# A change to a kernel

A Trainium2 kernel in raw Bass. Each change is traced through the code before it is run; then its result is given, and at the end why.

## The kernel

This version passes the check below. Parts that the changes do not touch are left out, as marked.

~~~python
from contextlib import ExitStack
import concourse.bass as bass
from concourse import mybir
P = 128
ALU = mybir.AluOpType
ACT = mybir.ActivationFunctionType
AX_X = mybir.AxisListType.X
F32 = mybir.dt.float32
F32R = mybir.dt.float32r
I16 = mybir.dt.int16
I32 = mybir.dt.int32
TILES = 25
PICKED = 8
FETCHED = TILES - PICKED
FOLD = 4
FOLD_BITS = 2
BANKS = 4
SLOTS = 5
PAIR = 2
CUT = 7
HALF = PICKED // 2
KEYS = 3
TURNS = 3
WIN = 112
NODE_P = 125
ROOM = 3
SUB = 4
EPS = 1e-5
CREDIT = SLOTS
def gnn_kernel(nc, x, src, dst, edge_attr, edge_w, edge_b, root_w, root_b, gamma, beta, pred_w, pred_b, out):
    N, D = x.shape
    E, F = edge_attr.shape
    L = edge_w.shape[0]
    FD = F * D
    GE = P * TILES
    G = E // GE
    BODIES = G // SLOTS
    PER = N // NODE_P
    CHUNKS = PER // SUB
    CN = NODE_P * SUB
    WINDOWS = -(-N // WIN)
    assert E == G * GE and G == BODIES * SLOTS and FD == P and D * (F + 1) <= 512
    assert N == NODE_P * PER and PER == CHUNKS * SUB and CHUNKS % SLOTS == 0 and CN <= 512
    FINE = -(-N // (P * FOLD))
    SELW = FINE * D
    assert SELW <= 512
    table = nc.dram_tensor("node_table", [N, D], F32, kind="Internal").ap()
    keys = nc.dram_tensor("edge_keys", [G * PICKED, P], I16, kind="Internal").ap()
    def parts(a, tail=""):
        v = a.rearrange(f"(g e) {tail} -> g e {tail}", g=G)
        return [w.rearrange(f"g (p j) {tail} -> g p j {tail}", p=P)
                for w in (v[:, 0:P * FETCHED], v[:, P * FETCHED:GE])]
# ... lines 53 to 56 left out
    with ExitStack() as ctx:
        def sb(name, shape, dt=F32):
            return ctx.enter_context(nc.sbuf_tensor(name, shape, dt))
        def ps(name, shape):
            return ctx.enter_context(nc.psum_tensor(name, shape, F32))
        def sem(name):
            return ctx.enter_context(nc.semaphore(name))
        idx = [sb(f"idx{u}", [P, FETCHED], I32) for u in range(SLOTS)]
        ea = [sb(f"ea{u}", [P, TILES, F]) for u in range(SLOTS)]
        xp = [sb(f"xp{i}", [P, TILES, D + FD]) for i in range(PAIR)]
# ... lines 67 to 70 left out
        xg = [sb(f"xg{u}", [P, TILES, D]) for u in range(SLOTS)]
# ... lines 72 to 79 left out
        nodes_raw, nodes_cut = (t[:].rearrange("p a b -> p (a b)")[:, 0:FOLD * SELW]
                                .rearrange("p (k f d) -> p k f d", k=FOLD, d=D) for t in xp)
        dst_rel = sb("dst_rel", [P, G, TILES])
        base_i = sb("base_i", [P, G], I32)
        far_i = sb("far_i", [P, 1], I32)
        scratch = xp[1][:].rearrange("p a b -> p (a b)")
        GP = G * PICKED
        assert PICKED == 2 * HALF and FOLD == 1 << FOLD_BITS and 3 * GP + PICKED * P // 2 <= TILES * (D + FD) and G <= P
        src_pick = scratch[:, 0:GP].bitcast(I32).rearrange("p (g j) -> p g j", g=G)
        src_int = scratch[:, GP:2 * GP].bitcast(I32).rearrange("p (g j) -> p g j", g=G)
        key_f = scratch[:, 2 * GP:3 * GP].rearrange("p (g j) -> p g j", g=G)
        key16 = scratch[0:G, 3 * GP:3 * GP + PICKED * P // 2].bitcast(I16).rearrange("q (c p) -> q c p", p=P)
        agg = sb("agg", [D, N + WIN])
        rows = sb("rows", [NODE_P, PER, D])
        x_nm = xp[0][0:NODE_P, :, :].rearrange("p a b -> p (a b)")[:, 0:PER * D].rearrange("p (m d) -> p m d", d=D)
        stage = [cut_room[0:NODE_P, 0, u * SUB * D:(u + 1) * SUB * D].rearrange("p (a b) -> p a b", b=D)
                 for u in range(SLOTS)]
# ... lines 97 to 111 left out
        low_id_i = sb("low_id_i", [P, FOLD], I32)
        col = sb("col", [P, P])
        row = sb("row", [P, 1])
        ident = sb("ident", [P, P])
        eps = sb("eps", [P, 1])
        z = sb("z", [WIN, D + FD])
        z_lower = sb("z_lower", [WIN, D + FD])
        zT = sb("zT", [P, WIN])
        zxT = sb("zxT", [D, WIN])
        low_p = col_i[:, 0:G].bitcast(F32)
        low_a = sb("low_a", [P, G])
# ... lines 123 to 131 left out
        bn_m = sb("bn_m", [D, 2])
        bn_d = sb("bn_d", [D, 1])
        bn_r = sb("bn_r", [D, 1])
        bn_a = sb("bn_a", [D, 1])
        bn_t = sb("bn_t", [D, 1])
        bn_b = sb("bn_b", [D, 1])
        bn_diag = sb("bn_diag", [D, 2 * D])
        far_idx = sb("far_idx", [P, TILES], I32)
        far_ea = sb("far_ea", [P, TILES, F])
        far_rel = sb("far_rel", [P, TILES])
        far_col = sb("far_col", [P, 1])
        far_col_i = sb("far_col_i", [P, 1], I32)
        bank = [ps(f"bank{i}", [P, 512]) for i in range(8)]
        p_z, p_agg = bank[0][0:WIN, 0:D + FD], bank[2][0:D, 0:WIN]
        p_parts = bank[0][0:WIN, 0:2 * (D + FD)]
        p_zT, p_zxT = bank[1][:, 0:WIN], bank[1][0:D, WIN:2 * WIN]
        p_sel = [bank[3 + i][:, 0:SELW] for i in range(BANKS)]
        p_t = [bank[i][0:NODE_P, 0:SUB * D].rearrange("p (m d) -> p m d", d=D) for i in range(TURNS)]
        p_norm = bank[6][0:NODE_P, 0:2 * D]
        p_r = [bank[i][0:D, 0:CN].rearrange("d (m p) -> d m p", m=SUB) for i in range(TURNS, 2 * TURNS)]
        s_const = sem("const_loaded")
        s_dst = sem("dst_loaded")
        s_iota = sem("iota_done")
        s_v = sem("vector_step")
        s_base = sem("base_step")
        s_baseT = sem("base_step_of_tensor")
        s_flag = sem("flag_ready")
        s_ident = sem("ident_ready")
        s_var = sem("variance_ready")
        s_std = sem("std_ready")
        s_rows = sem("rows_ready")
        s_table = sem("table_written")
        s_w = sem("weights_set")
        s_stats = sem("chunk_stats")
        s_bn = sem("norm_ready")
        s_first = sem("chunk_in_agg")
        s_stage = sem("chunk_staged")
# ... lines 169 to 174 left out
        s_node = sem("chunk_done")
        s_idx = [sem(f"edges_loaded{u}") for u in range(SLOTS)]
        s_gath = [sem(f"gathered{u}") for u in range(SLOTS)]
        s_src = sem("picked_sources_loaded")
        s_keyf = sem("keys_in_float")
        s_keyT = sem("keys_transposed")
        s_key16 = sem("keys_in_int16")
        s_keyd = sem("keys_written")
        s_key = [sem(f"keys_loaded{u}") for u in range(SLOTS)]
        s_nload = sem("nodes_loaded")
        s_tail = sem("tail_cleared")
        s_split = sem("upper_parts_ready")
        s_nodes = sem("nodes_split")
        s_dist = sem("distances_ready")
        s_low = sem("low_onehot_ready")
        s_pick = sem("tile_picked")
        s_taken = sem("pick_taken")
        s_xg = sem("picks_summed")
        s_xc = sem("rows_copied")
        s_hot = sem("onehot_ready")
        s_prod = sem("products_ready")
        s_seg = sem("segments_summed")
        s_cut = sem("products_cut")
        s_upper = sem("upper_parts_set")
        s_lower = sem("lower_parts_set")
        s_zl = sem("lower_sums_copied")
        s_z = sem("sums_joined")
        s_T = sem("sums_transposed")
        s_zT = sem("transposed_copied")
        s_mm = sem("messages_ready")
        s_add = sem("messages_added")
        s_x = sem("x_loaded")
        s_out = sem("output_written")
        s_mark = sem("wait_passed")
        s_fgo = sem("far_group_begun")
        s_fload = sem("far_edges_loaded")
        s_fgath = sem("far_gathered")
        s_fprod = sem("far_products_ready")
        s_fv = sem("far_vector_step")
        s_fhot = sem("far_onehot_ready")
# ... lines 215 to 221 left out
        def chunk_of(c):
            return agg[:, 0:N].rearrange("d (p m) -> d m p", m=PER)[:, bass.ds(c * SUB, SUB), :]
        def bodies(eng):
            yield 0, True, False
            with eng.Fori(1, BODIES - 1) as b:
                yield b, False, False
            yield BODIES - 1, False, True
        def node_chunks(eng, n0):
            with eng.Fori(0, CHUNKS // SLOTS) as cb:
                for u in range(SLOTS):
                    yield cb * SLOTS + u, u, n0 + cb * SLOTS + u
        def apart(eng):
            eng.sem_inc(s_mark, 1)
        FAR = WINDOWS - 1
        def farthest(eng):
            eng.wait_ge(s_flag, 1)
            return eng.value_load(far_i[0:1, 0:1], min_val=0, max_val=N)
        @block.sync
        def _(sp):
# ... lines 241 to 247 left out
            sp.dma_start(pw[:], pred_w).then_inc(s_const, 16)
            sp.dma_start(pb[:], pred_b[None, :].to_broadcast([NODE_P, D])).then_inc(s_const, 16)
            def write_table(layer):
                sp.wait_ge(s_rows, layer + 1)
                sp.dma_start(table.rearrange("(p m) d -> p m d", m=PER), rows[:]).then_inc(s_table, 16)
                sp.wait_ge(s_table, layer * 16 + 16)
                sp.wait_ge(s_tail, layer + 1)
                whole = N // P
                by_block = table[0:whole * P, :].rearrange("(m p) d -> p m d", p=P)
                for k in range(FOLD):
                    count = len(range(k, whole, FOLD))
                    sp.dma_start(nodes_raw[:, k, 0:count, :], by_block[:, k::FOLD, :]).then_inc(s_nload, 16)
                sp.dma_start(nodes_raw[0:N - whole * P, whole % FOLD, whole // FOLD, :],
                             table[whole * P:N, :]).then_inc(s_nload, 16)
            def load_far(layer):
                with sp.Fori(0, G) as g:
                    n = layer * G + g
                    sp.wait_ge(s_fgo, n + 1)
                    for cols, of_src, of_ea in ((cols_f, src_f, ea_f), (cols_p, src_p, ea_p)):
                        sp.dma_start(far_idx[:, cols], of_src[bass.ds(g, 1), :, :]
                                     .rearrange("g p j -> (g p) j")).then_inc(s_fload, 16)
                        sp.dma_start(far_ea[:, cols, :], of_ea[bass.ds(g, 1), :, :, :]
                                     .rearrange("g p j f -> (g p) j f")).then_inc(s_fload, 16)
            def load_edges(layer, b, u):
                sp.wait_ge(s_prod, layer * G + b * SLOTS + (u + 1))
                g = bass.ds(b * SLOTS + u, 1)
                sp.dma_start(idx[u][:], src_f[g, :, :].rearrange("g p j -> (g p) j")).then_inc(s_idx[u], 16)
                sp.dma_start(ea[u][:, cols_f, :], ea_f[g, :, :, :]
                             .rearrange("g p j f -> (g p) j f")).then_inc(s_idx[u], 16)
                sp.dma_start(ea[u][:, cols_p, :], ea_p[g, :, :, :]
                             .rearrange("g p j f -> (g p) j f")).then_inc(s_idx[u], 16)
            def load_keys(layer, b, u):
                sp.wait_ge(s_keyd, 16)
                sp.wait_ge(s_low, (layer * G + b * SLOTS) * 2 + (2 * u + 2 * CREDIT - 2))
                sp.dma_start(
                    key[u % KEYS][:].rearrange("p t e -> p (t e)"),
                    keys[bass.ds((b * SLOTS + u) * PICKED, PICKED), :].rearrange("(a t) e -> a (t e)", a=1)
                    .to_broadcast([P, PICKED * P])).then_inc(s_key[u], 16)
            AHEAD = 2
            def load_others(layer):
                for u in range(AHEAD, SLOTS):
                    load_keys(layer, 0, u)
                with sp.Fori(1, BODIES) as b:
                    for u in range(SLOTS):
                        load_edges(layer, b, u)
                        load_keys(layer, b, u)
                far = farthest(sp)
                with sp.If(far > WIN - 1):
                    load_far(layer)
                sp.sem_inc(s_mark, 1)
# ... lines 298 to 316 left out
        def _(pool):
# ... lines 318 to 321 left out
            def gather_far(layer):
                with pool.Fori(0, G) as g:
                    pool.wait_ge(s_fload, (layer * G + g) * 64 + 64)
                    apart(pool)
                    for j in range(TILES):
                        pool.indirect_dma_start(
                            out=xp[0][:, j, 0:D], out_offset=None, in_=table[:, :],
                            in_offset=bass.IndirectOffsetOnAxis(ap=far_idx[:, j:j + 1], axis=0),
                        ).then_inc(s_fgath, 16)
            def gather(layer):
                pool.wait_ge(s_table, layer * 16 + 16)
                apart(pool)
                with pool.Fori(0, BODIES) as b:
                    for u in range(SLOTS):
                        pool.wait_ge(s_idx[u], (layer * BODIES + b) * 48 + 48)
                        pool.wait_ge(s_seg, layer * G + b * SLOTS + (u + 1))
                        apart(pool)
                        for j in range(FETCHED):
                            pool.indirect_dma_start(
                                out=xg[u][:, j, :], out_offset=None, in_=table[:, :],
                                in_offset=bass.IndirectOffsetOnAxis(ap=idx[u][:, j:j + 1], axis=0),
                            ).then_inc(s_gath[u], 16)
                far = farthest(pool)
                with pool.If(far > WIN - 1):
                    gather_far(layer)
                pool.sem_inc(s_mark, 1)
# ... lines 348 to 351 left out
        def _(dve):
            steps = [0]
            def step(ins):
                steps[0] += 1
                ins.then_inc(s_v, 1)
                dve.wait_ge(s_v, steps[0])
            dve.sem_inc(s_xg, 1)
            dve.sem_inc(s_dist, 1)
            for _ in range(2 * CREDIT):
                dve.sem_inc(s_low, 1)
            for _ in range(PICKED):
                dve.sem_inc(s_taken, 1)
            def clear_tail():
                nc.vector.memset(nodes_raw[:, :, N // (P * FOLD):FINE, :], 0.0).then_inc(s_tail, 1)
            for _ in range(CREDIT):
                dve.sem_inc(s_prod, 1)
                dve.sem_inc(s_add, 1)
                dve.sem_inc(s_node, 1)
            dve.wait_ge(s_iota, 2 + FOLD)
            nc.vector.tensor_scalar(low_id[:], low_id_i[:], -1.0, None, ALU.mult)
            nc.vector.memset(one[:], 1.0)
            nc.vector.tensor_copy(col[:], col_i[:])
            nc.vector.memset(eps[:], EPS)
            nc.vector.memset(agg[:, N:N + WIN], 0.0)
            step(nc.vector.tensor_copy(row[:], row_i[:]))
            nc.vector.tensor_scalar(ident[:], col[:], row[:, 0:1], None, ALU.is_equal).then_inc(s_ident, 1)
            dve.wait_ge(s_x, 16)
            step(nc.vector.tensor_reduce(ln_m[:], x_nm, AX_X, ALU.add))
            step(nc.vector.tensor_scalar(ln_m[:], ln_m[:], 1.0 / D, None, ALU.mult))
            ln_mb = ln_m[:].unsqueeze(2).to_broadcast([NODE_P, PER, D])
            step(nc.vector.tensor_tensor(rows[:], x_nm, ln_mb, ALU.subtract))
            squares = (spread[0:NODE_P, :, :, :].rearrange("p a b c -> p (a b c)")[:, 0:PER * D]
                       .rearrange("p (m d) -> p m d", d=D))
            step(nc.vector.tensor_tensor(squares, rows[:], rows[:], ALU.mult))
            nc.vector.tensor_reduce(ln_v[:], squares, AX_X, ALU.add).then_inc(s_var, 1)
            dve.wait_ge(s_std, 1)
            step(nc.vector.reciprocal(ln_r[:], ln_v[:]))
            ln_rb = ln_r[:].unsqueeze(2).to_broadcast([NODE_P, PER, D])
            step(nc.vector.tensor_tensor(rows[:], rows[:], ln_rb, ALU.mult))
            clear_tail()
            nc.vector.tensor_scalar(rows[:], rows[:], 0.0, None, ALU.max).then_inc(s_rows, 1)
            dve.wait_ge(s_src, 16)
            step(nc.vector.tensor_scalar(src_int, src_pick, 7 + FOLD_BITS, None, ALU.logical_shift_right))
            step(nc.vector.tensor_copy(fine[:].rearrange("p (g j) -> p g j", g=G), src_int))
            step(nc.vector.tensor_scalar(src_int, src_pick, P * FOLD - 1, None, ALU.bitwise_and))
            nc.vector.tensor_copy(key_f, src_int).then_inc(s_keyf, 1)
            for c in range(PICKED):
                dve.wait_ge(s_keyT, c + 1)
                nc.vector.tensor_copy(key16[:, c, :], bank[c % 2][0:G, 0:P]).then_inc(s_key16, 1)
            dve.wait_ge(s_dst, 32)
            step(nc.vector.tensor_copy(dst_rel[:], dst_rel[:].bitcast(I32)))
# ... lines 403 to 405 left out
            dve.wait_ge(s_baseT, 1)
            step(nc.vector.tensor_reduce(low_c[:], bank[0][0:G, 0:P], AX_X, ALU.min))
            nc.vector.tensor_scalar(low_d[:], ident[0:G, 0:G], low_c[:], None, ALU.mult).then_inc(s_base, 1)
            dve.wait_ge(s_baseT, 2)
            nc.vector.tensor_copy(base_i[:], bank[1][:, 0:G])
            step(nc.vector.tensor_copy(low_a[:], bank[1][:, 0:G]))
            low_b = low_a[:].unsqueeze(2).to_broadcast([P, G, TILES])
            step(nc.vector.tensor_tensor(dst_rel[:], dst_rel[:], low_b, ALU.subtract))
            nc.vector.tensor_reduce(far_p[:], dst_rel[:].rearrange("p g j -> p (g j)"), AX_X,
                                    ALU.max).then_inc(s_base, 1)
            dve.wait_ge(s_baseT, 3)
            step(nc.vector.tensor_reduce(far_a[0:1, :], bank[0][0:1, 0:P], AX_X, ALU.max))
            nc.vector.tensor_copy(far_i[0:1, :], far_a[0:1, :]).then_inc(s_flag, 1)
            def set_weights(layer):
                nc.vector.tensor_copy(w_now[:], w_all[:, bass.ds(layer, 1), :].rearrange("p l o -> p (l o)"))
                nc.vector.tensor_copy(eb_now[:], eb_all[:, bass.ds(layer, 1), :].rearrange("p l o -> p (l o)"))
                nc.vector.tensor_copy(rw_now[:], rw_all[:, bass.ds(layer, 1), :].rearrange("p l o -> p (l o)")
                                      ).then_inc(s_w, 1)
            def root_sums(layer):
                for c, u, n in node_chunks(dve, layer * 2 * CHUNKS):
                    dve.wait_ge(s_root, n + (1 + CREDIT))
                    nc.vector.tensor_scalar(chunk_of(c), p_r[u % TURNS], rb_all[:, bass.ds(layer, 1)], None,
                                            ALU.add).then_inc(s_node, 1)
                dve.wait_ge(s_node, (layer * 2 + 1) * CHUNKS + CREDIT)
                apart(dve)
            def segments_far(layer):
                with dve.Fori(0, G) as g:
                    n = layer * G + g
                    done = n * (1 + 3 * FAR)
                    dve.sem_inc(s_fgo, 1)
                    nc.vector.tensor_copy(far_rel[:], dst_rel[:, bass.ds(g, 1), :].rearrange("p g j -> p (g j)"))
                    nc.vector.tensor_copy(far_col[:], low_a[:, bass.ds(g, 1)]).then_inc(s_fv, 1)
                    dve.wait_ge(s_fload, n * 64 + 64)
                    dve.wait_ge(s_fgath, n * (16 * TILES) + 16 * TILES)
                    products(xp[0], xp[0][:, :, 0:D], far_ea).then_inc(s_fprod, 1)
                    with dve.Fori(0, FAR) as w:
                        m = n * FAR + w
                        dve.wait_ge(s_fv, done + w * 3 + 1)
                        nc.vector.tensor_scalar(far_rel[:], far_rel[:], -float(WIN), None, ALU.add).then_inc(s_fv, 1)
                        nc.vector.tensor_scalar(far_col[:], far_col[:], float(WIN), float(N), ALU.add,
                                                ALU.min).then_inc(s_fv, 1)
                        dve.wait_ge(s_fv, done + w * 3 + 3)
                        onehots(hot[0], far_rel[:]).then_inc(s_fhot, 1)
                        nc.vector.tensor_copy(far_col_i[:], far_col[:]).then_inc(s_fv, 1)
                        dve.wait_ge(s_fv, done + w * 3 + 4)
                        apart(dve)
                        base = dve.value_load(far_col_i[0:1, 0:1], min_val=0, max_val=N)
                        here = agg[:, bass.ds(base, WIN)]
                        dve.wait_ge(s_fmm, m + 1)
                        nc.vector.tensor_tensor(here, here, p_agg, ALU.add).then_inc(s_fadd, 1)
                        dve.wait_ge(s_fadd, m + 1)
                        apart(dve)
            def onehots(buf, rel):
                return nc.vector.tensor_tensor(
                    buf[:], col[:, 0:WIN].unsqueeze(1).to_broadcast([P, TILES, WIN]),
                    rel.unsqueeze(2).to_broadcast([P, TILES, WIN]), ALU.is_equal)
            def products(buf, rows_of, features):
                xj = rows_of.unsqueeze(2).to_broadcast([P, TILES, F, D])
                ef = features[:].unsqueeze(3).to_broadcast([P, TILES, F, D])
                return nc.vector.tensor_tensor(
                    buf[:, :, D:D + FD].rearrange("p j (f d) -> p j f d", d=D), xj, ef, ALU.mult)
            def split_nodes(layer):
                dve.wait_ge(s_keyd, 16)
                dve.wait_ge(s_nload, (layer + 1) * (16 * (FOLD + 1)))
                nc.vector.tensor_scalar(nodes_cut.bitcast(I32), nodes_raw.bitcast(I32), -(1 << 12), None,
                                        ALU.bitwise_and).then_inc(s_split, 1)
                dve.wait_ge(s_split, layer + 1)
                nc.vector.tensor_copy(nodes[1][:], nodes_cut)
                nc.vector.tensor_tensor(nodes[0][:], nodes_raw, nodes_cut, ALU.subtract).then_inc(s_nodes, 1)
                dve.wait_ge(s_nodes, layer + 1)
            def compare_targets(layer, b, u):
                k = layer * G + b * SLOTS + u
                dve.wait_ge(s_seg, k + (CREDIT if u % SLOTS == 0 else CREDIT - 1))
                rel = dst_rel[:, bass.ds(b * SLOTS + u, 1), :].rearrange("p g j -> p (g j)")
                onehots(hot[u % SLOTS % PAIR], rel).then_inc(s_hot, 1)
            def take_picks(layer, b, u, half):
                k = layer * G + b * SLOTS + u
                t0, t1 = half * HALF, (half + 1) * HALF
                for t in range(t0, t1):
                    n = k * PICKED + t
                    dve.wait_ge(s_pick, n + (1 + PICKED))
                    if t == t0:
                        dve.wait_ge(s_xg, k * 2 + (half + 1))
                    nc.vector.scalar_tensor_tensor(
                        spread[:, t - t0, :, :].rearrange("p d f -> p f d"),
                        col[:, 0:FINE].unsqueeze(2).to_broadcast([P, FINE, D]),
                        fine[:, bass.ds((b * SLOTS + u) * PICKED + t, 1)],
                        p_sel[t % BANKS].rearrange("p (f d) -> p f d", d=D),
                        ALU.is_equal, ALU.mult).then_inc(s_taken, 1)
                dve.wait_ge(s_taken, k * PICKED + (t1 + PICKED))
                nc.vector.tensor_reduce(xg[u % SLOTS][:, FETCHED + t0:FETCHED + t1, :], spread[:, 0:t1 - t0, :, :],
                                        AX_X, ALU.add).then_inc(s_xg, 1)
            def multiply(layer, b, u):
                k = layer * G + b * SLOTS + u
                body = layer * BODIES + b
                dve.wait_ge(s_idx[u], body * 48 + 48)
                dve.wait_ge(s_gath[u], body * (16 * FETCHED) + 16 * FETCHED)
                dve.wait_ge(s_xg, k * 2 + 3)
                dve.wait_ge(s_seg, k + (CREDIT if u == 0 else CREDIT - 1))
                products(xp[u % PAIR], xg[u][:], ea[u]).then_inc(s_prod, 1)
            def cut_upper(layer, b, u):
                k = layer * G + b * SLOTS + u
                dve.wait_ge(s_xc, k + 1)
                dve.wait_ge(s_prod, k + (1 + CREDIT))
                nc.vector.tensor_scalar(xcut.bitcast(I32), xp[u % PAIR][:, 0:CUT, :].bitcast(I32), -(1 << 12), None,
                                        ALU.bitwise_and).then_inc(s_cut, 1)
            def take_lower(layer, b, u):
                k = layer * G + b * SLOTS + u
                dve.wait_ge(s_cut, k + 1)
                dve.wait_ge(s_seg, k + CREDIT)
                nc.vector.tensor_tensor(xparts[:, :, 1, :], xp[u % PAIR][:, 0:CUT, :], xcut,
                                        ALU.subtract).then_inc(s_lower, 1)
            def join(k):
                dve.wait_ge(s_zl, k + 1)
                nc.vector.tensor_tensor(z[:], z_lower[:], p_z, ALU.add).then_inc(s_z, 1)
            def add(layer, b, u):
                k = layer * G + b * SLOTS + u
                base = dve.value_load(base_i[0:1, bass.ds(b * SLOTS + u, 1)], min_val=0, max_val=N - 1)
                here = agg[:, bass.ds(base, WIN)]
                dve.wait_ge(s_mm, k + 1)
                dve.wait_ge(s_add, k + CREDIT)
                nc.vector.tensor_tensor(here, here, p_agg, ALU.add).then_inc(s_add, 1)
            def segments(layer):
                take_picks(layer, 0, 0, 0)
                take_picks(layer, 0, 0, 1)
                for b, first, last in bodies(dve):
                    for u in range(SLOTS):
                        another = not (last and u == SLOTS - 1)
                        early = (u + 1) % SLOTS != 0
                        multiply(layer, b, u)
                        if not (first and u == 0):
                            join(layer * G + b * SLOTS + u - 1)
                        if another:
                            take_picks(layer, b, u + 1, 0)
                        cut_upper(layer, b, u)
                        take_lower(layer, b, u)
                        if another:
                            if early:
                                compare_targets(layer, b, u + 1)
                            take_picks(layer, b, u + 1, 1)
                        if not (first and u == 0):
                            add(layer, b, u - 1)
                        if another and not early:
                            compare_targets(layer, b, u + 1)
                join(layer * G + (G - 1))
                add(layer, BODIES - 1, SLOTS - 1)
                dve.wait_ge(s_add, layer * G + (G + CREDIT))
                apart(dve)
                far = farthest(dve)
                with dve.If(far > WIN - 1):
                    segments_far(layer)
                dve.sem_inc(s_mark, 1)
            dve.wait_ge(s_const, 8 * 16)
            set_weights(0)
            compare_targets(0, 0, 0)
            split_nodes(0)
            root_sums(0)
            BN_STEPS = 6
            with dve.Fori(0, L - 1) as layer:
                segments(layer)
                taken = [0]
                def link(ins):
                    taken[0] += 1
                    ins.then_inc(s_v, 1)
                    dve.wait_ge(s_v, layer * BN_STEPS + (steps[0] + taken[0]))
                dve.sem_inc(s_sum, 1)
                clear_tail()
                for c, u, n in node_chunks(dve, (layer * 2 + 1) * CHUNKS):
                    nc.vector.bn_stats(bn_s[:, bass.ds(c, 1), :].rearrange("d c s -> d (c s)"),
                                       agg[:, bass.ds(c * CN, CN)]).then_inc(s_stats, 1)
                    dve.wait_ge(s_root, n + (1 + CREDIT))
                    nc.vector.tensor_copy(rows[:, bass.ds(c * SUB, SUB), :], p_t[u % TURNS]).then_inc(s_node, 1)
                dve.wait_ge(s_stats, layer * CHUNKS + CHUNKS)
# ... lines 579 to 590 left out
                dve.wait_ge(s_norm, layer + 1)
                dve.wait_ge(s_node, (layer * 2 + 2) * CHUNKS + CREDIT)
                apart(dve)
                scale, shift = (p_norm[:, i * D:(i + 1) * D].unsqueeze(1).to_broadcast([NODE_P, PER, D])
                                for i in range(2))
                link(nc.vector.tensor_tensor(rows[:], rows[:], scale, ALU.mult))
                link(nc.vector.tensor_tensor(rows[:], rows[:], shift, ALU.add))
                assert taken[0] == BN_STEPS
                nc.vector.tensor_scalar(rows[:], rows[:], 0.0, None, ALU.max).then_inc(s_rows, 1)
                compare_targets(layer + 1, 0, 0)
# ... lines 601 to 605 left out
            for c, u, n in node_chunks(dve, (2 * L - 1) * CHUNKS):
                dve.wait_ge(s_root, n + (1 + CREDIT))
                nc.vector.tensor_tensor(rows[:, bass.ds(c * SUB, SUB), :], p_t[u % TURNS],
                                        x_nm[:, bass.ds(c * SUB, SUB), :], ALU.add).then_inc(s_node, 1)
            dve.wait_ge(s_node, 2 * L * CHUNKS + CREDIT)
            nc.vector.tensor_tensor(rows[:], rows[:], pb[:].unsqueeze(1).to_broadcast([NODE_P, PER, D]),
                                    ALU.add).then_inc(s_rows, 1)
        @block.scalar
        def _(act):
# ... lines 615 to 621 left out
            with act.Fori(0, CHUNKS // SLOTS) as cb:
                for u in range(SLOTS):
                    c = cb * SLOTS + u
                    nc.scalar.activation(stage[u], rows[:, bass.ds(c * SUB, SUB), :], ACT.Copy).then_inc(s_stage, 1)
                for u in range(SLOTS):
                    c = cb * SLOTS + u
                    act.wait_ge(s_chT, cb * SLOTS + (u + 1))
                    nc.scalar.activation(chunk_of(c), p_r[u % TURNS], ACT.Copy).then_inc(s_first, 1)
            act.wait_ge(s_key16, PICKED)
            act.dma_start(keys.rearrange("(c q) p -> q c p", q=G), key16).then_inc(s_keyd, 16)
            act.wait_ge(s_first, CHUNKS)
            def normed(number, function=ACT.Relu, **norm):
                for c, u, n in node_chunks(act, number * CHUNKS):
                    act.wait_ge(s_root, n + 1)
                    nc.scalar.activation(hT[u][:], chunk_of(c), function, **norm).then_inc(s_hT, 1)
            normed(0)
            def copy_lower(k):
                act.wait_ge(s_seg, k + (1 + CREDIT))
                nc.scalar.activation(z_lower[:], p_parts[:, D + FD:], ACT.Copy).then_inc(s_zl, 1)
            def copy_upper(k):
                act.wait_ge(s_cut, k + 1)
                nc.scalar.activation(xparts[:, :, 0, :], xcut, ACT.Copy).then_inc(s_upper, 1)
            def copy_transposed(s_trans, count, s_copied):
                act.wait_ge(s_trans, count)
                nc.scalar.activation(zT[:], p_zT, ACT.Copy)
                nc.scalar.activation(zxT[:], p_zxT, ACT.Copy).then_inc(s_copied, 1)
            def copy_segments_far(layer):
                with act.Fori(0, G) as g:
                    with act.Fori(0, FAR) as w:
                        m = (layer * G + g) * FAR + w
                        act.wait_ge(s_fseg, m + 1)
                        nc.scalar.activation(z[:], p_z, ACT.Copy).then_inc(s_fz, 1)
                        copy_transposed(s_fT, m + 1, s_fzT)
            def compare_keys(layer, b, u, half):
                body = layer * BODIES + b + u // SLOTS
                k = layer * G + b * SLOTS + u
                u = u % SLOTS
                tiles = slice(half * HALF, (half + 1) * HALF)
                act.wait_ge(s_key[u], body * 16 + 16)
                act.wait_ge(s_pick, k * PICKED + (half + 1) * HALF)
                before = k * (4 * FOLD) + half * 2 * FOLD
                act.wait_ge(s_dist, before + 1)
                for f in range(FOLD):
                    nc.scalar.activation(distance[f][:], key[u % KEYS][:, tiles, :], ACT.Abs,
                                         bias=low_id[:, f:f + 1]).then_inc(s_dist, 1)
                for f in range(FOLD):
                    act.wait_ge(s_dist, before + f + 2)
                    nc.scalar.activation(low_hot[:, f, tiles, :], distance[f][:], ACT.Relu,
                                                bias=one[:], scale=-1.0).then_inc(s_dist, 1)
                act.wait_ge(s_dist, before + 2 * FOLD + 1)
                act.sem_inc(s_low, 1)
            def copy_rows(layer, b, u):
                k = layer * G + b * SLOTS + u
                act.wait_ge(s_gath[u], (layer * BODIES + b) * (16 * FETCHED) + 16 * FETCHED)
                act.wait_ge(s_xg, k * 2 + 3)
                act.wait_ge(s_seg, k + (CREDIT if u == 0 else CREDIT - 1))
                nc.scalar.activation(xp[u % PAIR][:, :, 0:D], xg[u][:], ACT.Copy).then_inc(s_xc, 1)
            def copy_segments(layer):
                for u, half in ((0, 0), (0, 1), (1, 0), (1, 1)):
                    compare_keys(layer, 0, u, half)
                for b, first, last in bodies(act):
                    for u in range(SLOTS):
                        k = layer * G + b * SLOTS + u
                        if not (first and u == 0):
                            copy_lower(k - 1)
                        copy_rows(layer, b, u)
                        if not (first and u == 0):
                            copy_transposed(s_T, k, s_zT)
                        copy_upper(k)
                        if not (last and u >= SLOTS - 2):
                            compare_keys(layer, b, u + 2, 0)
                            compare_keys(layer, b, u + 2, 1)
                copy_lower(layer * G + (G - 1))
                copy_transposed(s_T, (layer + 1) * G, s_zT)
                far = farthest(act)
                with act.If(far > WIN - 1):
                    copy_segments_far(layer)
                act.sem_inc(s_mark, 1)
            with act.Fori(0, L - 1) as layer:
                copy_segments(layer)
                act.wait_ge(s_sum, layer + 1)
                normed(layer * 2 + 1, ACT.Copy)
                act.wait_ge(s_var, layer + 2)
                nc.scalar.activation(bn_d[:], bn_m[:, 1:2], ACT.Sqrt, bias=eps[0:D, :]).then_inc(s_std, 1)
                act.wait_ge(s_bn, layer + 1)
                normed(layer * 2 + 2, bias=bn_b[:], scale=bn_a[:])
            copy_segments(L - 1)
            act.wait_ge(s_bn, L)
            normed(2 * L - 1)
        @block.tensor
        def _(pe):
            for _ in range(PICKED):
                pe.sem_inc(s_pick, 1)
            for _ in range(CREDIT):
                pe.sem_inc(s_root, 1)
                pe.sem_inc(s_seg, 1)
            pe.wait_ge(s_ident, 1)
            with pe.Fori(0, CHUNKS // SLOTS) as cb:
                for u in range(SLOTS):
# ... lines 721 to 723 left out
                    for m in range(SUB):
                        last = nc.tensor.transpose(p_r[u % TURNS][:, m, :], stage[u][:, m, :],
                                                   ident[0:NODE_P, 0:NODE_P])
                    last.then_inc(s_chT, 1)
            pe.wait_ge(s_keyf, 1)
            flat = key_f.rearrange("p g j -> p (g j)")
            for c in range(PICKED):
                if c >= 2:
                    pe.wait_ge(s_key16, c - 1)
                nc.tensor.transpose(bank[c % 2][0:G, 0:P], flat[:, c * G:(c + 1) * G], ident[:]).then_inc(s_keyT, 1)
            pe.wait_ge(s_key16, PICKED)
            pe.wait_ge(s_base, 1)
            nc.tensor.transpose(bank[0][0:G, 0:P], low_p[:], ident[:]).then_inc(s_baseT, 1)
            pe.wait_ge(s_base, 2)
            nc.tensor.matmul(bank[1][:, 0:G], ones[0:G, :], low_d[:], start=True, stop=True).then_inc(s_baseT, 1)
            pe.wait_ge(s_base, 3)
            nc.tensor.transpose(bank[0][0:1, 0:P], far_p[:], ident[:]).then_inc(s_baseT, 1)
            pe.wait_ge(s_first, CHUNKS)
            def root_products(layer):
                pe.wait_ge(s_w, layer + 1)
                apart(pe)
                for c, u, n in node_chunks(pe, layer * 2 * CHUNKS):
                    pe.wait_ge(s_hT, n + 1)
                    pe.wait_ge(s_node, n + (CREDIT - 1))
                    apart(pe)
                    nc.tensor.matmul(p_r[u % TURNS], rw_now[:], hT[u][:], start=True, stop=True).then_inc(s_root, 1)
            root_products(0)
            def sum_tiles(products, onehots):
                for j in (*range(CUT - 1), *range(CUT, TILES), CUT - 1):
                    ends = dict(start=j == 0, stop=j == CUT - 1)
                    if j < CUT:
                        last = nc.tensor.matmul(p_parts, onehots[:, j, :],
                                                xparts[:, j, :, :].rearrange("p a b -> p (a b)"), **ends)
                    else:
                        nc.tensor.matmul(p_z, onehots[:, j, :].bitcast(F32), products[:, j, :], **ends)
                return last
            def sum_tiles_far(products, onehots):
                for j in range(TILES):
                    last = nc.tensor.matmul(p_z, onehots[:, j, :].bitcast(F32), products[:, j, :],
                                            start=j == 0, stop=j == TILES - 1)
                return last
            def transpose_sums():
                nc.tensor.transpose(p_zT, z[:, D:D + FD], ident[0:WIN, 0:WIN])
                return nc.tensor.transpose(p_zxT, z[:, 0:D], ident[0:WIN, 0:WIN])
            def messages():
                nc.tensor.matmul(p_agg, w_now[:], zT[:], start=True, stop=False)
                return nc.tensor.matmul(p_agg, eb_now[:], zxT[:], start=False, stop=True)
            def segment_sums_far(layer):
                with pe.Fori(0, G) as g:
                    pe.wait_ge(s_fprod, layer * G + g + 1)
                    apart(pe)
                    with pe.Fori(0, FAR) as w:
                        m = (layer * G + g) * FAR + w
                        pe.wait_ge(s_fhot, m + 1)
                        sum_tiles_far(xp[0], hot[0]).then_inc(s_fseg, 1)
                        pe.wait_ge(s_fz, m + 1)
                        transpose_sums().then_inc(s_fT, 1)
                        pe.wait_ge(s_fzT, m + 1)
                        messages().then_inc(s_fmm, 1)
            def pick(layer, b, u, t):
                k = layer * G + b * SLOTS + u
                if t % HALF == 0:
                    pe.wait_ge(s_low, k * 2 + (t // HALF + 1 + 2 * CREDIT))
                before = t - BANKS if t >= BANKS else max(range(t, PICKED, BANKS)) - PICKED
                pe.wait_ge(s_taken, k * PICKED + (before + 1 + PICKED))
                for f in range(FOLD):
                    for i in (1, 0):
                        last = nc.tensor.matmul(
                            p_sel[t % BANKS], low_hot[:, f, t, :],
                            nodes[i][:, f, :, :].rearrange("p f d -> p (f d)"),
                            start=(f, i) == (0, 1), stop=(f, i) == (FOLD - 1, 0))
                last.then_inc(s_pick, 1)
            def transposes_of(k):
                pe.wait_ge(s_z, k + 1)
                transpose_sums().then_inc(s_T, 1)
            def messages_of(k):
                pe.wait_ge(s_zT, k + 1)
                pe.wait_ge(s_add, k + CREDIT)
                messages().then_inc(s_mm, 1)
            def segment_sums(layer):
                pe.wait_ge(s_nodes, layer + 1)
                apart(pe)
                pe.wait_ge(s_node, (layer * 2 + 1) * CHUNKS + CREDIT)
                apart(pe)
                for t in range(PICKED):
                    pick(layer, 0, 0, t)
                for b, first, last in bodies(pe):
                    for u in range(SLOTS):
# ... lines 812 to 820 left out
                        pe.wait_ge(s_xc, k + 1)
                        pe.wait_ge(s_prod, k + (1 + CREDIT))
                        pe.wait_ge(s_upper, k + 1)
                        pe.wait_ge(s_lower, k + 1)
                        sum_tiles(xp[u % PAIR], hot[u % PAIR]).then_inc(s_seg, 1)
                transposes_of(layer * G + (G - 1))
                messages_of(layer * G + (G - 1))
# ... lines 828 to 831 left out
            with pe.Fori(0, L - 1) as layer:
                segment_sums(layer)
                for c, u, n in node_chunks(pe, (layer * 2 + 1) * CHUNKS):
                    pe.wait_ge(s_hT, n + 1)
                    pe.wait_ge(s_node, n + (CREDIT - 1))
                    apart(pe)
                    for m in range(SUB):
                        last = nc.tensor.transpose(p_t[u % TURNS][:, m, :], hT[u][:, m, :], ident[0:D, 0:D])
                    last.then_inc(s_root, 1)
                pe.wait_ge(s_diag, layer + 1)
                apart(pe)
# ... lines 843 to 845 left out
            for c, u, n in node_chunks(pe, (2 * L - 1) * CHUNKS):
                pe.wait_ge(s_hT, n + 1)
                pe.wait_ge(s_node, n + (CREDIT - 1))
                apart(pe)
                for m in range(SUB):
                    last = nc.tensor.matmul(p_t[u % TURNS][:, m, :], hT[u][:, m, :], pw[:], start=True, stop=True)
                last.then_inc(s_root, 1)
def kernel(**inputs):
    import numpy as _np
# ... lines 855 to 866 left out
    for name, a in laid.items():
        a = _np.ascontiguousarray(a)
        arrays[f"in_{name}"] = a
        args.append(nc.dram_tensor(f"in_{name}", a.shape, _mybir.dt.from_np(a.dtype), kind="ExternalInput").ap())
    o = nc.dram_tensor("out_x", w["x"].shape, _mybir.dt.float32, kind="ExternalOutput").ap()
# ... lines 872 to 875 left out
~~~

## The check

Each version is built for the chip and then run in the instruction-level simulator with its race detector on. The run must end, and the outputs must be finite and agree with the reference within bounds. A version can fail by a data race, a semaphore race, a deadlock, NaN or inf, wrong values, a read of memory that it has not written, or a refusal by the build. The simulator fills memory that was never written with NaN and refuses most reads of bytes that still belong to an earlier tile.

## Change 1, to the kernel above

~~~diff
--- before.py
+++ after.py
@@ -147,6 +147,10 @@
         p_zT, p_zxT = bank[1][:, 0:WIN], bank[1][0:D, WIN:2 * WIN]
         p_sel = [bank[3 + i][:, 0:SELW] for i in range(BANKS)]
         p_t = [bank[i][0:NODE_P, 0:SUB * D].rearrange("p (m d) -> p m d", d=D) for i in range(TURNS)]
+        WIDE = TILES * F
+        assert PAIR * WIDE + WIN <= 512
+        p_ea = [bank[7][:, i * WIDE:(i + 1) * WIDE].rearrange("p (j f) -> p j f", f=F) for i in range(PAIR)]
+        p_col = bank[7][:, PAIR * WIDE:PAIR * WIDE + WIN]
         p_norm = bank[6][0:NODE_P, 0:2 * D]
         p_r = [bank[i][0:D, 0:CN].rearrange("d (m p) -> d m p", m=SUB) for i in range(TURNS, 2 * TURNS)]
         s_const = sem("const_loaded")
@@ -191,6 +195,8 @@
         s_taken = sem("pick_taken")
         s_xg = sem("picks_summed")
         s_xc = sem("rows_copied")
+        s_ea = sem("features_in_psum")
+        s_col = sem("columns_in_psum")
         s_hot = sem("onehot_ready")
         s_prod = sem("products_ready")
         s_seg = sem("segments_summed")
@@ -374,6 +380,7 @@
             nc.vector.memset(eps[:], EPS)
             nc.vector.memset(agg[:, N:N + WIN], 0.0)
             step(nc.vector.tensor_copy(row[:], row_i[:]))
+            nc.vector.tensor_copy(p_col, col[:, 0:WIN]).then_inc(s_col, 1)
             nc.vector.tensor_scalar(ident[:], col[:], row[:, 0:1], None, ALU.is_equal).then_inc(s_ident, 1)
             dve.wait_ge(s_x, 16)
             step(nc.vector.tensor_reduce(ln_m[:], x_nm, AX_X, ALU.add))
@@ -437,7 +444,7 @@
                     nc.vector.tensor_copy(far_col[:], low_a[:, bass.ds(g, 1)]).then_inc(s_fv, 1)
                     dve.wait_ge(s_fload, n * 64 + 64)
                     dve.wait_ge(s_fgath, n * (16 * TILES) + 16 * TILES)
-                    products(xp[0], xp[0][:, :, 0:D], far_ea).then_inc(s_fprod, 1)
+                    products(xp[0], xp[0][:, :, 0:D], far_ea[:]).then_inc(s_fprod, 1)
                     with dve.Fori(0, FAR) as w:
                         m = n * FAR + w
                         dve.wait_ge(s_fv, done + w * 3 + 1)
@@ -457,11 +464,11 @@
                         apart(dve)
             def onehots(buf, rel):
                 return nc.vector.tensor_tensor(
-                    buf[:], col[:, 0:WIN].unsqueeze(1).to_broadcast([P, TILES, WIN]),
+                    buf[:], p_col.unsqueeze(1).to_broadcast([P, TILES, WIN]),
                     rel.unsqueeze(2).to_broadcast([P, TILES, WIN]), ALU.is_equal)
             def products(buf, rows_of, features):
                 xj = rows_of.unsqueeze(2).to_broadcast([P, TILES, F, D])
-                ef = features[:].unsqueeze(3).to_broadcast([P, TILES, F, D])
+                ef = features.unsqueeze(3).to_broadcast([P, TILES, F, D])
                 return nc.vector.tensor_tensor(
                     buf[:, :, D:D + FD].rearrange("p j (f d) -> p j f d", d=D), xj, ef, ALU.mult)
             def split_nodes(layer):
@@ -498,11 +505,11 @@
             def multiply(layer, b, u):
                 k = layer * G + b * SLOTS + u
                 body = layer * BODIES + b
-                dve.wait_ge(s_idx[u], body * 48 + 48)
+                dve.wait_ge(s_ea, k + 1)
                 dve.wait_ge(s_gath[u], body * (16 * FETCHED) + 16 * FETCHED)
                 dve.wait_ge(s_xg, k * 2 + 3)
                 dve.wait_ge(s_seg, k + (CREDIT if u == 0 else CREDIT - 1))
-                products(xp[u % PAIR], xg[u][:], ea[u]).then_inc(s_prod, 1)
+                products(xp[u % PAIR], xg[u][:], p_ea[u % PAIR]).then_inc(s_prod, 1)
             def cut_upper(layer, b, u):
                 k = layer * G + b * SLOTS + u
                 dve.wait_ge(s_xc, k + 1)
@@ -525,7 +532,15 @@
                 dve.wait_ge(s_mm, k + 1)
                 dve.wait_ge(s_add, k + CREDIT)
                 nc.vector.tensor_tensor(here, here, p_agg, ALU.add).then_inc(s_add, 1)
+            def copy_features(layer, b, u):
+                body = layer * BODIES + b + u // SLOTS
+                k = layer * G + b * SLOTS + u
+                u = u % SLOTS
+                dve.wait_ge(s_idx[u], body * 48 + 48)
+                dve.wait_ge(s_prod, k + (CREDIT if u == 0 else CREDIT - 1))
+                nc.vector.tensor_copy(p_ea[u % PAIR], ea[u][:]).then_inc(s_ea, 1)
             def segments(layer):
+                copy_features(layer, 0, 0)
                 take_picks(layer, 0, 0, 0)
                 take_picks(layer, 0, 0, 1)
                 for b, first, last in bodies(dve):
@@ -536,6 +551,7 @@
                         if not (first and u == 0):
                             join(layer * G + b * SLOTS + u - 1)
                         if another:
+                            copy_features(layer, b, u + 1)
                             take_picks(layer, b, u + 1, 0)
                         cut_upper(layer, b, u)
                         take_lower(layer, b, u)
@@ -555,6 +571,7 @@
                 with dve.If(far > WIN - 1):
                     segments_far(layer)
                 dve.sem_inc(s_mark, 1)
+            dve.wait_ge(s_col, 1)
             dve.wait_ge(s_const, 8 * 16)
             set_weights(0)
             compare_targets(0, 0, 0)
~~~

### Trace

1. The diff, hunk by hunk.
 - Hunk 1: `WIDE = TILES * F`, an assert, `p_ea[0..1]` and `p_col` carved out of `bank[7]`.
 - Hunk 2: semaphores `s_ea`, `s_col`.
 - Hunk 3: DVE copies `col[:, 0:WIN]` to `p_col`, incrementing `s_col`.
 - Hunk 4: the far path passes `far_ea[:]`.
 - Hunk 5: `onehots` reads `p_col`; `products` takes an AP.
 - Hunk 6: `multiply` waits on `s_ea` in place of `s_idx[u]` and reads `p_ea[u % PAIR]`.
 - Hunk 7: `copy_features`, called once before the picks of a layer's first group.
 - Hunk 8: `copy_features(layer, b, u + 1)` after `join`.
 - Hunk 9: `dve.wait_ge(s_col, 1)`.

2. Do the regions fit one bank? F and D are not printed. FD is 128, and the assert needs 50F + 112 <= 512, so F <= 8. `SELW <= 512` limits D from the other side. With N near 10000, FINE is 20 and D cannot exceed 25, so D = 16 and F = 8. Then WIDE = 200 and 2*200 + 112 = 512 words, which is 2048 bytes, exactly one bank. The columns are 0..199, 200..399 and 400..511, so nothing overlaps and the assert holds. If the shapes give a smaller F, there is room left.

3. Does another name own bank 7? `p_z`, `p_parts` and `p_t` use banks 0 to 2, `p_agg` bank 2, `p_zT` and `p_zxT` bank 1, `p_sel` banks 3 to 6, `p_norm` bank 6, `p_r` banks 3 to 5. The bank definitions are printed without a gap and none reaches 7. Direct uses such as `bank[c % 2]` reach 0 and 1. On the printed lines only DVE touches bank 7, so no two engines can collide there.

4. Operand legality. The Trainium skill's PSUM page lets VectorE read PSUM, write it in 4-byte dtypes, and take at most one tensor input from PSUM. `onehots` has `p_col` in PSUM and `rel` in SBUF (`dst_rel` or `far_rel`). `products` has `xg[u]` or `xp[0]` in SBUF and `p_ea` in PSUM, while the far path has both inputs in SBUF. Both copies write F32. Each instruction has one PSUM input at most, and all starts are multiples of 4 bytes. The broadcast views keep the shapes they had: `p_col` is [P, WIN] before `unsqueeze(1)`, and `p_ea` is [P, TILES, F] before `unsqueeze(3)`.

5. Is `features` always an AP after `[:]` was dropped? There are two printed callers: `far_ea[:]` and `p_ea[u % PAIR]`, which comes from `rearrange`. Both are APs.

6. `p_col` RAW. It reads `col`, written by `tensor_copy(col[:], col_i[:])` before the later `step(nc.vector.tensor_copy(row[:], row_i[:]))`. That step waits for `s_v`, raised on completion of a later instruction. The DVE queue is strict FIFO, and other VectorE instructions stand between the write and the read as well. `ident` reads the same bytes under the same order. The readers of `p_col` are all `onehots` calls, and the first is `compare_targets(0, 0, 0)`. `dve.wait_ge(s_col, 1)` precedes it. Nothing rewrites `p_col`, since `p_ea[1]` ends at its start.

7. `p_ea` write before read. Iteration k=0: `copy_features(layer, 0, 0)` raises `s_ea` to 1 in layer 0, and `multiply` waits for 1. At k=0 the next copy (k=1) raises 2, and `multiply` at k=1 waits for 2. Middle trip b=1, u=4, layer 0: k=9, the call has u=5, so body = 1 + 1 = 2, k = 10, u becomes 0. It waits `s_idx[0]` >= 144, the third load of slot 0, and writes `p_ea[0]`; `multiply(b=2, u=0)` reads `p_ea[0]` after `s_ea` >= 11. `k` is computed before `u % SLOTS`, so the values agree. Last trip: `another` is false, so a layer makes 1 + (G-1) = G copies, and layer 1 begins with k = G and wait G+1. The counts agree.

8. `p_ea` overwrite. The buffer goes by u % 2: 0,1,0,1,0 and then 0 again. Is the 4 to 0 repeat guarded? For u=0 the copy for k waits `s_prod` >= k + 5. The start credit is 5 and products j bring it to 6 + j, so this means products k-1 has completed, the last reader of buffer 0. For u=1..4 the wait is k + 4, meaning products k-2, the last reader of that parity. At k=10: >= 15, products 9 done. At k=11 the previous reader of `p_ea[1]` is k=8 (u=3); the wait 15 covers it too. At k=1 the wait is 5, the credit alone, and `p_ea[1]` has no earlier reader. At a layer boundary k = G takes the u=0 arm. The repeat is covered.

9. `ea[u]` reuse. `load_edges` for group k waits `s_prod` >= k + 1, so products k-5 is complete. The reader of `ea[u]` is now copy k-5, not the products. Products k-5 was issued behind `dve.wait_ge(s_ea, k-5+1)`, so its completion follows the copy's completion. The chain copy, `s_ea`, products, `s_prod`, SP is complete. `idx[u]` is read by Pool's gathers, and `multiply` still waits `s_gath[u]`.

10. Can the `s_idx` or `s_ea` waits be met by the wrong increments? The next 48 on `s_idx[u]` are issued only after that group's products, which come behind both the copy's wait and the gathers. An `s_ea` increment k+2 is issued only after `multiply` k has passed its wait. Both counts are exact.

11. Does the earlier `s_idx` wait close a cycle? At iteration k DVE now needs load k+1 before `take_picks(u + 1, 0)`, `cut_upper` and `take_lower` of k. Load k+1 waits for products k-4, already issued. Ahead of it in SP's queue is `load_keys` of k, which waits `s_low` >= 2k + 8. The credit is 10, so key comparisons through k-2 are needed. ACT does those in iteration k-4, after `copy_upper(k-4)`, and they wait for picks of k-3, whose takes DVE made in iteration k-4. None needs DVE work that follows the new wait. With k=9: load 10 needs products 5, and keys 9 need comparison 7, made at ACT iteration 5. No cycle appears there.

12. The start of a layer: `copy_features(layer, 0, 0)` needs that layer's first edge load. Its issue point is left out (lines 298 to 316). `load_edges` waits only `s_prod` >= layer*G + 1, met by the preceding layer's products, and the node table depends on `s_rows`, issued before `segments`. Pool also needs this same load for the gathers. The copy's own wait, `s_prod` >= layer*G + 5, is met by the preceding layer's products. The printed lines give no cycle.

13. Neighbours of the added copies: `join` before reads `z_lower` and bank 0; `take_picks` after reads `p_sel` and writes `spread`. Neither shares bytes with `p_ea` or `ea`. The `s_seg` and `s_xg` waits of `multiply` remain. Values are plain F32 copies of `ea` and `col`, so products and one-hots hold the same numbers. In the far path `far_ea` keeps its `s_fload` wait. Two more semaphores join a list of under a hundred. SBUF does not grow.

14. Weighing. No certain or possible fault is found. The riskiest access is the `p_ea[0]` overwrite when u goes from 4 to 0, closed by `dve.wait_ge(s_prod, k + (CREDIT if u == 0 else CREDIT - 1))`. The remaining doubt is the unseen placement of the first edge loads and any unseen use of bank 7. The forecast is that the version passes.

Verdict before the run: it passes the check (chance of passing: 88 in 100).

### Result

The version passed the check. It also gave the right result on a Trainium2 chip.

## Why change 1 passed

A near version failed with a data race:

~~~text
PsumBankConflict: PSUM bank conflict (core 0): DVE READ(bank7) and the earlier Activation WRITE(bank7) both use PSUM bank 7, partitions 0-31, and nothing orders them: the earlier instruction is Activation instruction #116 and engine DVE is only synchronized with Activation instructions through #114.
Prior Instruction I-5446 : ACT Activation wait:S[products_ready]>=R[Activation_tmp_5292] out=[dt.float32@bank7_set+200:[[512, 128], [1, 200]]] in=[dt.float32@ea1_set:[[200, 128], [1, 200]], 0, 1, 0] func=ActivationFunctionType.Copy  update:S[features_in_psum]++1
[cut]
~~~

From that version to this one:

~~~diff
--- before.py
+++ after.py
@@ -533,5 +533,13 @@
                 dve.wait_ge(s_add, k + CREDIT)
                 nc.vector.tensor_tensor(here, here, p_agg, ALU.add).then_inc(s_add, 1)
+            def copy_features(layer, b, u):
+                body = layer * BODIES + b + u // SLOTS
+                k = layer * G + b * SLOTS + u
+                u = u % SLOTS
+                dve.wait_ge(s_idx[u], body * 48 + 48)
+                dve.wait_ge(s_prod, k + (CREDIT if u == 0 else CREDIT - 1))
+                nc.vector.tensor_copy(p_ea[u % PAIR], ea[u][:]).then_inc(s_ea, 1)
             def segments(layer):
+                copy_features(layer, 0, 0)
                 take_picks(layer, 0, 0, 0)
                 take_picks(layer, 0, 0, 1)
@@ -544,4 +552,5 @@
                             join(layer * G + b * SLOTS + u - 1)
                         if another:
+                            copy_features(layer, b, u + 1)
                             take_picks(layer, b, u + 1, 0)
                         cut_upper(layer, b, u)
@@ -685,13 +694,5 @@
                 act.wait_ge(s_seg, k + (CREDIT if u == 0 else CREDIT - 1))
                 nc.scalar.activation(xp[u % PAIR][:, :, 0:D], xg[u][:], ACT.Copy).then_inc(s_xc, 1)
-            def copy_features(layer, b, u):
-                body = layer * BODIES + b + u // SLOTS
-                k = layer * G + b * SLOTS + u
-                u = u % SLOTS
-                act.wait_ge(s_idx[u], body * 48 + 48)
-                act.wait_ge(s_prod, k + (CREDIT if u == 0 else CREDIT - 1))
-                nc.scalar.activation(p_ea[u % PAIR], ea[u][:], ACT.Copy).then_inc(s_ea, 1)
             def copy_segments(layer):
-                copy_features(layer, 0, 0)
                 for u, half in ((0, 0), (0, 1), (1, 0), (1, 1)):
                     compare_keys(layer, 0, u, half)
@@ -705,6 +706,4 @@
                             copy_transposed(s_T, k, s_zT)
                         copy_upper(k)
-                        if not (last and u == SLOTS - 1):
-                            copy_features(layer, b, u + 1)
                         if not (last and u >= SLOTS - 2):
                             compare_keys(layer, b, u + 2, 0)
~~~

Bank 7 holds both `p_ea` halves and `p_col`. The place most likely to break is therefore the bank, not the columns. Filling `p_ea[1]` while another instruction reads `p_ea[0]` or `p_col` touches different bytes of one bank.

In the near version `copy_features` ran on ScalarE. The message shows that copy, `out=[dt.float32@bank7_set+200...`, writing `p_ea[1]` after a wait on `products_ready`; the only other wait in its `copy_features` is on the loads, `s_idx[u]`. A DVE read of bank 7 was unordered with it. For `u` 1 to 4 that wait is `k + (CREDIT - 1)`, which proves products k-2 complete. It leaves the `p_col` reads in `onehots` free to run. Which DVE read collided is cut; likely one of those.

This version issues `nc.vector.tensor_copy(p_ea[u % PAIR], ea[u][:])` from `segments`, so every printed access to bank 7 is on DVE. With one engine in the bank there is no pair of engines to collide. The `s_prod` and `s_ea` waits order the bytes.

The deciding rule comes from the PSUM skill page and agrees with the message: two engines must not touch one bank and quadrant together, disjoint columns and reads included. The page says such a collision gives error 1004 and wrong data; the near version on a chip: not run.

The trace in hindsight. The forecast was right. Step 3 decided it: only DVE reaches bank 7 on the printed lines. Steps 7 to 9 then close the ordering of the bytes.

Step 8 is false in one phrase: for `u=1..4`, "products k-2, the last reader of that parity". For `u=1` the last reader is k-3, as its own example shows (k=11, reader k=8). The wait through k-2 still covers it.

Step 2 guessed N near 10000. The message's 200-column copy confirms WIDE = 200, hence F = 8 and 512 columns in all. Step 12 rested on the left-out first edge loads, and step 3 on unseen uses of bank 7. The pass settles both for the simulated run. Step 14 named the slot 4 to 0 overwrite as riskiest, while the near failure was bank sharing between engines.

To carry over. When a change places several buffers in one PSUM bank, list which engine issues each access to that bank. Waits that protect only the bytes of one buffer do not keep two engines apart in the same bank and quadrant.
